# A change to a kernel

A Trainium2 kernel in raw Bass. Each change is traced through the code before it is run; then its result is given, and at the end why.

## The inputs

From the reference program:

~~~python
kernel_name = 'mk_adaln_ffn_d2_seqx_r4_a31d63'
~~~

The reference program's inputs, by name, type and shape:

~~~text
x: float32 [32, 64, 1024]
itok_B_0_15: int32 [32]
L0_cond_weights: float32 [16, 64, 64]
L0_ffn_w12: float32 [2048, 1024]
L0_ffn_b12: float32 [2048]
L0_ffn_w3: float32 [1024, 1024]
L0_ffn_b3: float32 [1024]
L1_cond_W: float32 [1024, 1024]
L1_cond_lora_A: float32 [16, 1024, 16]
L1_cond_lora_B: float32 [16, 16, 1024]
L1_ffn_W_org: float32 [1024, 1024]
L1_ffn_lora_down: float32 [8, 1024, 64]
L1_ffn_lora_up: float32 [8, 64, 1024]
L1_ffn_lora_keys: float32 [8, 128]
L1_ffn_Wq: float32 [128, 1024]
~~~

## The kernel

This version passes the check below. Parts that the changes do not touch are left out, as marked.

~~~python
from contextlib import ExitStack
import concourse.bass as bass
from concourse import mybir
from concourse.alu_op_type import AluOpType as ALU
F32 = mybir.dt.float32
F32R = mybir.dt.float32r
I32 = mybir.dt.int32
ACT = mybir.ActivationFunctionType
AX_X = mybir.AxisListType.X
P = 128
B, S, D = 32, 64, 1024
K = D // P
HALVES = 2
TOK = B * S // HALVES
TN = 512
TILES = TOK // TN
BT = TN // S
BH = TOK // S
PAIRS = BH // 2
RANK = 16
E, ER = 8, 64
KE = E * ER // P
NCOND = 16
KEY = 128
SCORE_SCALE = 1.0 / (S * KEY ** 0.5)
PRODUCTS = 7
IN_X = (0, 2, 3, 4)
TO_BLOCK = (0, 0, 2, 3, 1, 3, 2)
W11, W12, W21, W22, WE = range(5)
W_OF = (W11, W21, WE, W11, W22, W12, W21)
KINDS = ("up0", "up1", "down", "lin", "expin", "base", "expup")
STAGES = [(h, kind) for h in range(HALVES) for kind in KINDS]
NSTAGE = len(STAGES)
NPAIR = {"expup": 2}
NGROUP = {"expin": 2}
LAST = NSTAGE * PRODUCTS - 1
def np_of(s):
    return NPAIR.get(STAGES[s][1], 4)
def ng_of(s):
    return NGROUP.get(STAGES[s][1], 4)
def stage_of(h, kind):
    return h * len(KINDS) + KINDS.index(kind)
def phase_of(h, kind, i):
    return stage_of(h, kind) * PRODUCTS + i
def groups_of(s, j):
    n = ng_of(s) // 2
    return range(j * n, (j + 1) * n)
def act_first(n):
    s, i = divmod(n, PRODUCTS)
    kind = STAGES[s][1]
    if kind in ("up0", "up1"):
        if i in (0, 2, 3):
            return [("snap", n, 0)] if i != 2 else [("snap", n, 0)] + [("silu", n - 1, g) for g in groups_of(s, 1)]
    if kind in ("lin", "expin") and i in (0, 2, 3, 4):
        return [("snap", n, 0)]
    return []
def act_second(n):
    s, i = divmod(n, PRODUCTS)
    kind = STAGES[s][1]
    if kind in ("up0", "up1"):
# ... lines 61 to 66 left out
    if kind in ("lin", "expin") and i in (0, 2, 3, 4):
        return [("snap", n, 1)]
    return []
def dve_part(n, j):
    s, i = divmod(n, PRODUCTS)
    kind = STAGES[s][1]
    if kind in ("up0", "up1"):
        if i in (1, 5, 6):
            return [("add", n, j)]
        return [("gate", n, g) for g in groups_of(s, j)] if i == 4 else []
    if kind == "down":
        return [("add", n, j)] if i in (0, 2, 3) else [("addb", n, g) for g in groups_of(s, j)]
    if kind in ("lin", "expin"):
        return [("add", n, j)] if i in (1, 5, 6) else []
    return [("add", n, j)]
def dve_post(n):
    s, i = divmod(n, PRODUCTS)
    kind = STAGES[s][1]
    if kind in ("up0", "up1") and i == 6:
        return [("gate", n, g) for g in range(ng_of(s))]
    if kind == "expin":
        return {4: [("scale", n, 0)], 5: [("scale", n, 1)], 6: [("scale", n, 3), ("scale", n, 2)]}.get(i, [])
    return []
GROUP_AT, SNAP_AT, SUM_AT = {}, {}, {}
# ... lines 91 to 97 left out
def group_end(n):
    return GROUP_AT[n, ng_of(n // PRODUCTS) - 1]
def t_at(n, j):
    return 2 * n + j + 1
S_ORDER = {"S1": 1, "S2": 2, "S4": 3, "S3": 4}
def s_at(s, name):
    return 4 * s + S_ORDER[name]
T_ORDER = ("T1", "T2", "T3", "T4")
def tmade_at(s, name, j):
    k = T_ORDER.index(name)
    return 8 * s + (2 * j + k + 1 if k < 2 else 5 + 2 * (k - 2) + j)
def build(nc, x_pairs, x_t, idx, cond_t, b_upgate, b_down, lora_a, lora_b, keys_t, wq_t,
          w_up0, w_up1, w_down, w_lin, w_expin, w_base, w_expup, out_t):
    w_dram = {"up0": w_up0, "up1": w_up1, "down": w_down, "lin": w_lin, "expin": w_expin,
              "base": w_base, "expup": w_expup}
    with ExitStack() as ctx:
        def sb(name, shape, dt=F32):
            return ctx.enter_context(nc.sbuf_tensor(name, shape, dt))
        def sem(name):
            return ctx.enter_context(nc.semaphore(name))
        r = sb("r", [P, 10, 4 * TN])
        s_hi, s_lo = sb("s_hi", [P, 2, 4 * TN], F32R), sb("s_lo", [P, 2, 4 * TN], F32R)
        t_hi, t_lo = sb("t_hi", [P, 2, 16 * P], F32R), sb("t_lo", [P, 2, 16 * P], F32R)
        w = sb("w", [P, 5, 16 * P])
        st = sb("st", [P, 2, 4 * TN])
        cond_sb = sb("cond_sb", [P, NCOND, S])
        mix = sb("mix", [P, PAIRS, P])
        xr = sb("xr", [P, TILES, TN])
        wq_sb = sb("wq_sb", [P, K * KEY])
        idx_sb = sb("idx_sb", [1, B], I32)
        b_up_sb = sb("b_up_sb", [P, 2 * K])
        b_dn_sb = sb("b_dn_sb", [P, K])
        keys_sb = sb("keys_sb", [P, E])
        mask = sb("mask", [P, BT])
        ident = sb("ident", [BH, BH])
        y_sum = sb("y_sum", [P, K, BH])
        q_sb = sb("q_sb", [P, BH])
        smax, sbias = sb("smax", [BH, 1]), sb("sbias", [BH, 1])
        ssum, sinv = sb("ssum", [BH, 1]), sb("sinv", [BH, 1])
        sexp = sb("sexp", [BH, E])
        coef_rows = sb("coef_rows", [BH, E, ER])
        coef = sb("coef", [P, KE, BH])
        banks = ctx.enter_context(nc.psum_tensor("banks", [P, 8, TN], F32))
        router = banks[:, 7, :]
        lora_b_sb = r[:, 8, :].rearrange("p (t m) -> p t m", t=TILES)
        lora_a_sb = r[:, 9, :].rearrange("p (t k c) -> p t k c", t=TILES, k=K)
        a_raw = xr[:, :, :].rearrange("p t n -> p (t n)")
        idx_loaded = sem("idx_loaded")
        cond_loaded = sem("cond_loaded")
        small_loaded = sem("small_loaded")
        wq_loaded = sem("wq_loaded")
        mix_zeroed = sem("mix_zeroed")
        consts_made = sem("consts_made")
        mix_made = [sem("mix_made0"), sem("mix_made1"), sem("mix_made2")]
        x_loaded = [sem(f"x_loaded{c}") for c in range(4)]
        mixed_full = sem("mixed_full")
        mixed_copied = sem("mixed_copied")
        w_loaded = [sem(f"w_loaded{b}") for b in range(4)]
        t_made = sem("t_made")
        t_hi_done, t_ready = sem("t_hi_done"), sem("t_ready")
        s_made = sem("s_made")
        s_hi_done, s_ready = sem("s_hi_done"), sem("s_ready")
        group_done = sem("group_done")
        snapped, summed = sem("snapped"), sem("summed")
        xres_loaded = [sem(f"xres_loaded{b}") for b in range(4)]
        a_gathered, b_gathered = sem("a_gathered"), sem("b_gathered")
        a_laid = sem("a_laid")
        b_diffed = sem("b_diffed")
        xr_full, xr_ready = sem("xr_full"), sem("xr_ready")
        y_summed = sem("y_summed")
        q_full, q_copied = sem("q_full"), sem("q_copied")
        scores_full = sem("scores_full")
        max_done, bias_done, exp_done = sem("max_done"), sem("bias_done"), sem("exp_done")
        inv_done, rows_done = sem("inv_done"), sem("rows_done")
        coef_full, coef_ready = sem("coef_full"), sem("coef_ready")
        stored = [sem(f"stored{b}") for b in range(4)]
        def first_block(h, own):
            return (0 if h == 0 else 4) if own else (4 if h == 0 else 0)
        def act_blocks(s):
            h, kind = STAGES[s]
            if kind == "expup":
                return [r[:, 8 + b // 2, (b % 2) * 2 * TN:(b % 2 + 1) * 2 * TN] for b in range(4)]
            base = first_block(h, kind in ("up0", "up1", "lin"))
            return [r[:, base + b, :] for b in range(4)]
        def out_blocks(s):
            h, kind = STAGES[s]
            p, q = first_block(h, True), first_block(h, False)
            if kind in ("up0", "up1"):
                sub = int(kind[2])
                return [r[:, q + sub, :], None, r[:, q + 2 + sub, :], r[:, 8, :]]
            if kind == "lin":
                return [r[:, q + b, :] for b in range(4)]
            if kind == "expin":
                return [r[:, 8 + b // 2, (b % 2) * 2 * TN:(b % 2 + 1) * 2 * TN] for b in range(4)]
            return [r[:, p + b, :] for b in range(4)]
        def bank_of(n, g):
            return g if n % PRODUCTS in IN_X else 4 + g
        def half_banks(n, j):
            s = n // PRODUCTS
            g = groups_of(s, j)
            return banks[:, bank_of(n, g[0]):bank_of(n, g[-1]) + 1, :].rearrange("p b m -> p (b m)")
        def half_block(n, j, b=None):
            s, i = divmod(n, PRODUCTS)
            size = ng_of(s) // 2 * TN
            return out_blocks(s)[TO_BLOCK[i] if b is None else b][:, j * size:(j + 1) * size]
        def group_block(n, g, b=None):
            s, i = divmod(n, PRODUCTS)
            return out_blocks(s)[TO_BLOCK[i] if b is None else b][:, g * TN:(g + 1) * TN]
        def t_range(n, j):
            s = n // PRODUCTS
            size = ng_of(s) * np_of(s) * P // 2
            return slice(j * size, (j + 1) * size)
        def s_range(n):
            return slice(0, np_of(n // PRODUCTS) * TN)
        def s_source(n):
            s, i = divmod(n, PRODUCTS)
            a = act_blocks(s)
            return (a[0], a[1], st[:, 1, s_range(n)], st[:, 0, s_range(n)], st[:, 1, s_range(n)],
                    st[:, 0, s_range(n)], a[3])[i]
        def wait_block(eng, s, b):
            h, kind = STAGES[s]
            if kind in ("up0", "up1"):
                eng.wait_ge(mixed_copied, h * PAIRS + (PAIRS // 2 if b < 2 else PAIRS))
            elif kind == "down":
                made = phase_of(h, "up0" if b % 2 == 0 else "up1", 4 if b < 2 else 6)
                eng.wait_ge(summed, SUM_AT["gate", made, 3])
            elif kind == "lin":
                eng.wait_ge(summed, SUM_AT["addb", phase_of(h, "down", (1, 4, 6, 5)[b]), 3])
            elif kind in ("expin", "base"):
                made = phase_of(h, "lin", (1, 4, 6, 5)[b])
                if b == 1:
                    eng.wait_ge(snapped, SNAP_AT["snap", made, 1])
                else:
                    eng.wait_ge(summed, SUM_AT["add", made, 1])
            else:
                eng.wait_ge(summed, SUM_AT["scale", phase_of(h, "expin", (4, 5, 6, 6)[b]), b])
        def wait_taken(eng, n, g):
            s, i = divmod(n, PRODUCTS)
            j = 0 if g in groups_of(s, 0) else 1
            for what in (("snap", n, j),):
                if what in SNAP_AT:
                    eng.wait_ge(snapped, SNAP_AT[what])
            for what in (("add", n, j), ("addb", n, g), ("gate", n, g)):
                if what in SUM_AT and not (what[0] == "gate" and i == 6):
                    eng.wait_ge(summed, SUM_AT[what])
        def make_mixing(eng, copy, half, blocks):
            with eng.Fori(0, PAIRS // 2) as i:
                for parity, j in blocks:
                    rows = slice(j * S, (j + 1) * S)
                    v = eng.value_load(idx_sb[0:1, bass.ds(i * 4 + (half * BH + parity * 2 + j), 1)],
                                       min_val=0, max_val=NCOND - 1)
                    eng.wait_ge(cond_loaded, 32)
                    copy(mix[rows, bass.ds(i * 2 + parity, 1), rows].rearrange("p a m -> p (a m)"),
                         cond_sb[rows, bass.ds(v, 1), :].rearrange("p a m -> p (a m)")).then_inc(
                        mix_made[j * (1 + parity)], 1)
        def sync_engine(sp):
            sp.dma_start(idx_sb[:, :], idx).then_inc(idx_loaded, 16)
            def load_w(s, b):
                n = s * PRODUCTS
                if s > 0:
                    last = {W11: 3, W22: 4, W12: 5, W21: 6}[b]
                    sp.wait_ge(t_ready, t_at(n - PRODUCTS + last, 1))
                if s > 0 and b == W22:
                    sp.wait_ge(t_made, tmade_at(s - 1, "T3", 1))
                sp.dma_start(w[:, b, 0:ng_of(s) * np_of(s) * P], w_dram[STAGES[s][1]][b]).then_inc(w_loaded[b], 16)
            def load_x(h, c):
                if c >= 4:
                    sp.wait_ge(mixed_full, h * PAIRS + c - 3)
                elif h > 0:
                    sp.wait_ge(s_ready, phase_of(h - 1, "expup", 5 if c < 2 else 4) + 1)
                sp.dma_start(st[:, c % 4 // 2, c % 2 * D:(c % 2 + 1) * D], x_pairs[h * PAIRS + c]).then_inc(
                    x_loaded[c % 4], 16)
            def load_xres(h, b):
                up = stage_of(h, "up1")
                if b == 3:
                    sp.wait_ge(s_ready, up * PRODUCTS + 6 + 1)
                else:
                    sp.wait_ge(s_made, s_at(up, "S4" if b == 1 else "S3"))
                m, t = b % 2, b // 2
                src = x_t[m * 4:(m + 1) * 4, :, h * TOK + t * TN:h * TOK + (t + 1) * TN]
                sp.dma_start(r[:, first_block(h, True) + b, :].rearrange("p (k n) -> p k n", n=TN),
                             src.rearrange("k p n -> p k n")).then_inc(xres_loaded[b], 16)
            def gather_a(h, t):
                if h + t > 0:
                    sp.wait_ge(a_laid, h * TILES + t)
                if h > 0 and t == 0:
                    sp.wait_ge(group_done, group_end(phase_of(h - 1, "lin", 6)))
                with sp.Fori(0, BT) as b:
                    v = sp.value_load(idx_sb[0:1, bass.ds(b + (h * BH + t * BT), 1)], min_val=0, max_val=NCOND - 1)
                    sp.dma_start(a_raw[:, bass.ds(b * P, P)], lora_a[v]).then_inc(a_gathered, 16)
            def gather_b(h):
                sp.wait_ge(summed, SUM_AT["gate", phase_of(h, "up1", 6), 3])
                for b in range(BH):
                    v = sp.value_load(idx_sb[0:1, h * BH + b:h * BH + b + 1], min_val=0, max_val=NCOND - 1)
                    rows = slice(b % BT * RANK, (b % BT + 1) * RANK)
                    sp.dma_start(lora_b_sb[rows, b // BT, :], lora_b[v]).then_inc(b_gathered, 16)
            load_x(0, 0)
            load_x(0, 1)
# ... lines 296 to 332 left out
        def pool_engine(pool):
            pool.wait_ge(idx_loaded, 16)
            make_mixing(pool, pool.tensor_copy, 0, [(0, 0), (1, 0)])
            for dst, src in ((b_up_sb, b_upgate), (b_dn_sb, b_down), (keys_sb, keys_t)):
                pool.dma_start(dst[:, :], src).then_inc(small_loaded, 16)
            pool.memset(mask[:, :], 1.0).then_inc(consts_made, 1)
            pool.memset(ident[:, :], 0.0).then_inc(consts_made, 1)
            pool.wait_ge(consts_made, 2)
            pool.affine_select(out=mask[:, :], in_=mask[:, :], compare_op=ALU.is_ge, fill=0.0, base=0,
                               pattern=[[-RANK, BT]], channel_multiplier=1).then_inc(consts_made, 1)
            pool.wait_ge(consts_made, 3)
            pool.affine_select(out=mask[:, :], in_=mask[:, :], compare_op=ALU.is_ge, fill=0.0, base=RANK - 1,
                               pattern=[[RANK, BT]], channel_multiplier=-1).then_inc(consts_made, 1)
            pool.affine_select(out=ident[:, :], in_=ident[:, :], compare_op=ALU.not_equal, fill=1.0, base=0,
                               pattern=[[-1, BH]], channel_multiplier=1).then_inc(consts_made, 1)
            for s in range(NSTAGE):
                h, kind = STAGES[s]
# ... lines 350 to 353 left out
                if kind == "down" and h + 1 < HALVES:
                    pool.wait_ge(mixed_full, (h + 1) * PAIRS)
                    make_mixing(pool, pool.tensor_copy, h + 1, [(0, 0), (1, 0)])
                    pool.wait_ge(mix_made[0], (h + 2) * PAIRS)
                    make_mixing(pool, pool.tensor_copy, h + 1, [(0, 1), (1, 1)])
                    for parity in range(2):
                        pool.wait_ge(mix_made[1 + parity], (h + 2) * (PAIRS // 2))
        def tensor_engine(pe):
            def product(out, n, g, p, start, stop):
                slot, at = n % 2, (g * np_of(n // PRODUCTS) + p) * P
                w_hi, w_lo = t_hi[:, slot, at:at + P], t_lo[:, slot, at:at + P]
                x_hi, x_lo = s_hi[:, slot, p * TN:(p + 1) * TN], s_lo[:, slot, p * TN:(p + 1) * TN]
                pe.matmul(out, w_hi, x_hi, start=start, stop=False, skip_group_check=True)
                pe.matmul(out, w_hi, x_lo, start=False, stop=False, skip_group_check=True)
                return pe.matmul(out, w_lo, x_hi, start=False, stop=stop, skip_group_check=True)
            def wait_bank_free(n, g):
                s, i = divmod(n, PRODUCTS)
                h, kind = STAGES[s]
                if kind == "up0" and i < 2:
                    pe.wait_ge(mixed_copied, h * PAIRS + (5, 7)[i] + g // 2)
                elif kind == "expin" and i == 0 or kind == "base" and i == 0 and g < 2:
                    wait_taken(pe, n - PRODUCTS + 4, g)
                elif i == 0 and kind == "base":
                    wait_taken(pe, n - 2 * PRODUCTS + 4, g)
                elif i == 0:
                    wait_taken(pe, n - PRODUCTS + 4, g)
                elif i == 1 and kind == "lin":
                    wait_taken(pe, n - PRODUCTS + 5, g)
                    if g in (0, 3):
                        pe.wait_ge(xr_ready, h * TILES + (1 if g == 0 else 2))
                elif i == 1 and kind == "base" and g >= 2:
                    wait_taken(pe, n - 2 * PRODUCTS + 5, g)
                    pe.wait_ge(coef_ready, h + 1)
                elif i == 1:
                    wait_taken(pe, n - PRODUCTS + 5, g)
                else:
                    wait_taken(pe, n - {2: 2, 3: 1, 4: 1, 5: 4, 6: 1}[i], g)
            def lora_out(n, g, start, stop):
                i = n % PRODUCTS
                t, col = (1 if i >= 5 else 0), (g if i in (1, 6) else 4 + g) * P
                return pe.matmul(banks[:, bank_of(n, g), :], lora_b_sb[:, t, col:col + P], xr[:, t, :],
                                 start=start, stop=stop, skip_group_check=True)
            def lora_in(h, t, bank):
                s = stage_of(h, "lin")
                pe.wait_ge(a_laid, h * TILES + t + 1)
                wait_taken(pe, s * PRODUCTS - 1, bank - 4)
                for b in (2 * t, 2 * t + 1):
                    wait_block(pe, s, b)
                for k in range(K):
                    x1 = act_blocks(s)[2 * t + k // 4][:, k % 4 * TN:(k % 4 + 1) * TN]
                    last = pe.matmul(banks[:, bank, :], lora_a_sb[:, t, k, :], x1, start=(k == 0), stop=(k == K - 1))
                last.then_inc(xr_full, 1)
            def mixing(h):
                for c in range(PAIRS):
                    bank = 2 * (c % 4)
                    pe.wait_ge(mix_made[0], h * PAIRS + c + 1)
                    pe.wait_ge(mix_made[1 + c % 2], h * (PAIRS // 2) + c // 2 + 1)
                    pe.wait_ge(x_loaded[c % 4], (h * 2 + c // 4 + 1) * 16)
                    if c >= 4:
                        pe.wait_ge(mixed_copied, h * PAIRS + c - 3)
                    elif h > 0:
                        for g in (bank % 4, bank % 4 + 1):
                            wait_taken(pe, phase_of(h - 1, "expup", 4 if bank < 4 else 6), g)
                    out = banks[:, bank:bank + 2, :].rearrange("p a (k m) -> p (a k) m", m=P)
                    x_c = st[:, c % 4 // 2, c % 2 * D:(c % 2 + 1) * D]
                    for k in range(K):
                        last = pe.matmul(out[:, k, :], x_c[:, k * P:(k + 1) * P], mix[:, c, :], start=True, stop=True)
                    last.then_inc(mixed_full, 1)
            def route(h, i):
                if i == 1:
                    pe.wait_ge(wq_loaded, 16)
                    pe.wait_ge(y_summed, (h + 1) * 4)
                    wait_taken(pe, phase_of(h, "lin", 6), 3)
                    for k in range(K):
                        last = pe.matmul(router[:, 0:BH], wq_sb[:, k * P:(k + 1) * P], y_sum[:, k, :],
                                         start=(k == 0), stop=(k == K - 1))
                    last.then_inc(q_full, 1)
                if i == 2:
                    pe.wait_ge(q_copied, h + 1)
                    pe.wait_ge(small_loaded, 48)
                    pe.matmul(router[0:BH, 32:32 + E], q_sb[:, :], keys_sb[:, :],
                              start=True, stop=True).then_inc(scores_full, 1)
                if i == 4:
                    pe.wait_ge(rows_done, h + 1)
                    pe.wait_ge(consts_made, 5)
                    for k in range(KE):
                        rows = coef_rows[:, 2 * k:2 * k + 2, :].rearrange("b e r -> b (e r)")
                        last = pe.matmul(router[:, 64 + k * BH:64 + (k + 1) * BH], rows, ident[:, :],
                                         start=True, stop=True)
                    last.then_inc(coef_full, 1)
            pe.wait_ge(mix_zeroed, 2)
            for n in range(LAST + 1):
                s, i = divmod(n, PRODUCTS)
                h, kind = STAGES[s]
                if kind == "up0" and i == 0:
                    mixing(h)
                if kind == "lin" and i < 2:
                    lora_in(h, i, (4, 7)[i])
                for g in range(ng_of(s)):
                    pe.wait_ge(s_ready, n + 1)
                    pe.wait_ge(t_ready, t_at(n, 0 if g in groups_of(s, 0) else 1))
                    if s > 0 or i > 1 or kind == "up0":
                        wait_bank_free(n, g)
                    out = banks[:, bank_of(n, g), :]
                    lora = kind == "lin" and i in (1, 4, 5, 6)
                    for p in range(np_of(s)):
                        end = p == np_of(s) - 1 and not lora
                        last = product(out, n, g, p, i in (0, 1, 5) and p == 0, end)
                    if lora:
                        pe.wait_ge(xr_ready, h * TILES + (2 if i >= 5 else 1))
                        pe.wait_ge(b_gathered, (h + 1) * BH * 16)
                        if i == 6:
                            pe.wait_ge(b_diffed, h + 1)
                        last = lora_out(n, g, False, True)
                    last.then_inc(group_done, 1)
                if kind == "expin":
                    route(h, i)
        def scalar_engine(act):
            for j in range(2):
                act.dma_start(cond_sb[j * S:(j + 1) * S, :, :], cond_t).then_inc(cond_loaded, 16)
            act.wait_ge(idx_loaded, 16)
            make_mixing(act, act.copy, 0, [(1, 1)])
            def s_split(n):
                s, i = divmod(n, PRODUCTS)
                if n >= 2:
                    act.wait_ge(group_done, group_end(n - 2))
                if i in (0, 1, 6):
                    wait_block(act, s, {0: 0, 1: 1, 6: 3}[i])
                else:
                    act.wait_ge(s_made, s_at(s, {2: "S2", 3: "S1", 4: "S4", 5: "S3"}[i]))
                act.copy(s_hi[:, n % 2, s_range(n)], s_source(n)).then_inc(s_hi_done, 1)
            def t_split(n):
                s, i = divmod(n, PRODUCTS)
                for j in range(2):
                    if n >= 2:
                        act.wait_ge(group_done, group_end(n - 2))
                    if i in (0, 1, 4):
                        act.wait_ge(w_loaded[W_OF[i]], (s + 1) * 16)
                    else:
                        act.wait_ge(t_made, tmade_at(s, {2: "T2", 3: "T1", 5: "T3", 6: "T4"}[i], j))
                    cols = t_range(n, j)
                    act.copy(t_hi[:, n % 2, cols], w[:, W_OF[i], cols]).then_inc(t_hi_done, 1)
            def take(whats):
                for op, n, at in whats:
                    s, i = divmod(n, PRODUCTS)
                    h, kind = STAGES[s]
                    if op == "snap":
                        act.wait_ge(group_done, GROUP_AT[n, groups_of(s, at)[-1]])
                        if kind == "up0" and h > 0 and i in (0, 2):
                            act.wait_ge(stored[TO_BLOCK[i] // 2 * 2], 32)
                        if kind == "up1" and h > 0 and i in (0, 2):
                            act.wait_ge(stored[TO_BLOCK[i] // 2 * 2 + 1], 32)
                        if kind == "up1" and i == 3:
                            act.wait_ge(summed, SUM_AT["gate", n - PRODUCTS + 3, 3])
                        act.copy(half_block(n, at), half_banks(n, at)).then_inc(snapped, 1)
                    else:
                        sub, j = int(kind[2]), (0 if at in groups_of(s, 0) else 1)
                        act.wait_ge(small_loaded, 48)
                        act.wait_ge(summed, SUM_AT["add", n, j])
                        m = sub * 4 + at
                        act.activation(group_block(n, at), group_block(n, at), ACT.Silu,
                                       bias=b_up_sb[:, m:m + 1]).then_inc(snapped, 1)
            def mixing(h):
                for c in range(PAIRS):
                    t = c // (PAIRS // 2)
                    act.wait_ge(mixed_full, h * PAIRS + c + 1)
                    base = first_block(h, True) + 2 * t
                    dst = r[:, base:base + 2, :].rearrange("p a (k n) -> p (a k) n", n=TN)
                    src = banks[:, 2 * (c % 4):2 * (c % 4) + 2, :].rearrange("p a (k m) -> p (a k) m", m=P)
                    act.copy(dst[:, :, c % 4 * P:(c % 4 + 1) * P], src).then_inc(mixed_copied, 1)
                    if c == PAIRS // 2 - 1:
                        s_split(phase_of(h, "up0", 0))
            def lay_a(h, t):
                act.wait_ge(a_gathered, (h * TILES + t + 1) * BT * 16)
                if h > 0 and t == 0:
                    act.wait_ge(group_done, group_end(phase_of(h - 1, "expup", 6)))
                act.copy(lora_a_sb[:, t, :, :].rearrange("p k (b c) -> p k b c", c=RANK),
                         a_raw.rearrange("p (b k c) -> p k b c", k=K, c=RANK)).then_inc(a_laid, 1)
            def store(h, b, j):
                act.wait_ge(summed, SUM_AT["add", phase_of(h, "expup", (1, 4, 6, 5)[b]), j])
                m, t = b % 2, b // 2
                k = m * 4 + 2 * j
                dst = out_t[k:k + 2, :, h * TOK + t * TN:h * TOK + (t + 1) * TN].rearrange("k p n -> p k n")
                src = r[:, first_block(h, True) + b, j * 2 * TN:(j + 1) * 2 * TN].rearrange("p (k n) -> p k n", n=TN)
                act.dma_start(dst, src).then_inc(stored[b], 16)
            t_split(0)
            mixing(0)
            for n in range(LAST + 1):
                s, i = divmod(n, PRODUCTS)
                h, kind = STAGES[s]
                if n > 0:
                    take(act_second(n - 1))
# ... lines 546 to 560 left out
                        store(h, b, 0)
                        store(h, b, 1)
                    if i == 6:
                        store(h, 2, 0)
                        store(h, 2, 1)
                        if h + 1 < HALVES:
                            mixing(h + 1)
            for b in range(4):
                act.wait_ge(stored[b], HALVES * 2 * 16)
        def vector_engine(dve):
            def lo(out, value, hi):
                return dve.tensor_tensor(out, value, hi.bitcast(F32), ALU.subtract)
            dve.memset(mix[0:S, :, S:P], 0.0).then_inc(mix_zeroed, 1)
            dve.memset(mix[S:P, :, 0:S], 0.0).then_inc(mix_zeroed, 1)
            dve.wait_ge(idx_loaded, 16)
            make_mixing(dve, dve.tensor_copy, 0, [(0, 1)])
            def s_split(n):
                dve.wait_ge(s_hi_done, n + 1)
                lo(s_lo[:, n % 2, s_range(n)], s_source(n), s_hi[:, n % 2, s_range(n)]).then_inc(s_ready, 1)
            def t_split(n):
                for j in range(2):
                    cols = t_range(n, j)
                    dve.wait_ge(t_hi_done, t_at(n, j))
                    lo(t_lo[:, n % 2, cols], w[:, W_OF[n % PRODUCTS], cols],
                       t_hi[:, n % 2, cols]).then_inc(t_ready, 1)
            def t_sums(s, i):
                n = s * PRODUCTS
                for j in range(2):
                    cols = t_range(n, j)
                    if i == 0:
                        dve.wait_ge(w_loaded[W12], (s + 1) * 16)
                        dve.wait_ge(t_ready, t_at(n, j))
                        dve.tensor_tensor(w[:, W11, cols], w[:, W12, cols], w[:, W11, cols],
                                          ALU.subtract).then_inc(t_made, 1)
                        dve.wait_ge(w_loaded[W22], (s + 1) * 16)
# ... lines 596 to 609 left out
            def s_sum(s, name):
                a, n = act_blocks(s), s * PRODUCTS
                lower, upper = st[:, 0, s_range(n)], st[:, 1, s_range(n)]
                if name == "S1":
# ... lines 614 to 617 left out
                    if STAGES[s][1] == "up0":
                        dve.wait_ge(mixed_full, (STAGES[s][0] + 1) * PAIRS)
                    dve.tensor_tensor(lower, a[2], a[3], ALU.add).then_inc(s_made, 1)
                elif name == "S2":
                    wait_block(dve, s, 0)
# ... lines 623 to 631 left out
            def take(whats):
                for op, n, at in whats:
                    s, i = divmod(n, PRODUCTS)
                    h, kind = STAGES[s]
                    if op == "add":
                        dve.wait_ge(group_done, GROUP_AT[n, groups_of(s, at)[-1]])
                        if kind in ("up0", "up1", "lin", "expin"):
                            dve.wait_ge(snapped, SNAP_AT["snap", n - {1: 1, 5: 2, 6: 4}[i], at])
                        elif kind == "down":
                            dve.wait_ge(xres_loaded[TO_BLOCK[i]], (h + 1) * 16)
                        elif i in (1, 5, 6):
                            dve.wait_ge(summed, SUM_AT["add", n - {1: 1, 5: 2, 6: 4}[i], at])
                        dve.tensor_tensor(half_block(n, at), half_banks(n, at), half_block(n, at),
                                          ALU.add).then_inc(summed, 1)
                    elif op == "addb":
                        j = 0 if at in groups_of(s, 0) else 1
                        dve.wait_ge(group_done, GROUP_AT[n, at])
                        if i == 4:
                            dve.wait_ge(xres_loaded[1], (h + 1) * 16)
                            dve.wait_ge(small_loaded, 48)
                        else:
                            dve.wait_ge(summed, SUM_AT["add", n - {1: 1, 5: 2, 6: 4}[i], j])
                            dve.wait_ge(small_loaded, 48)
                        m = TO_BLOCK[i] % 2 * 4 + at
                        dve.scalar_tensor_tensor(out=group_block(n, at), in0=banks[:, bank_of(n, at), :],
                                                 scalar=b_dn_sb[:, m:m + 1], in1=group_block(n, at),
                                                 op0=ALU.add, op1=ALU.add).then_inc(summed, 1)
                    elif op == "gate":
                        sub = int(kind[2])
                        m = K + sub * 4 + at
                        if i == 4:
                            dve.wait_ge(group_done, GROUP_AT[n, at])
                            dve.wait_ge(snapped, SNAP_AT["silu", n - 3, at])
                            up, gate = banks[:, bank_of(n, at), :], group_block(n, at, 0)
                        else:
                            j = 0 if at in groups_of(s, 0) else 1
                            dve.wait_ge(snapped, SNAP_AT["silu", n, at])
                            dve.wait_ge(summed, SUM_AT["add", n - 1, j])
                            up, gate = group_block(n, at, 3), group_block(n, at, 2)
                        dve.wait_ge(small_loaded, 48)
                        dve.scalar_tensor_tensor(out=gate, in0=up, scalar=b_up_sb[:, m:m + 1], in1=gate,
                                                 op0=ALU.add, op1=ALU.mult).then_inc(summed, 1)
                    else:
                        dve.wait_ge(coef_ready, h + 1)
                        made = n // PRODUCTS * PRODUCTS + (1, 4, 6, 5)[at]
                        if at == 1:
                            dve.wait_ge(snapped, SNAP_AT["snap", made, 1])
                        else:
                            dve.wait_ge(summed, SUM_AT["add", made, 1])
                        t, m = at // 2, at % 2
                        block = out_blocks(s)[at].rearrange("p (k b n) -> p k b n", k=2, n=S)
                        by = coef[:, 2 * m:2 * m + 2, t * BT:(t + 1) * BT].unsqueeze(3).to_broadcast([P, 2, BT, S])
                        dve.tensor_tensor(block, block, by, ALU.mult).then_inc(summed, 1)
            def mask_xr(h, t, bank):
                dve.wait_ge(consts_made, 5)
                dve.wait_ge(xr_full, h * TILES + t + 1)
                dve.tensor_tensor(xr[:, t, :].rearrange("p (b n) -> p b n", n=S),
                                  banks[:, bank, :].rearrange("p (b n) -> p b n", n=S),
                                  mask[:, :].unsqueeze(2).to_broadcast([P, BT, S]), ALU.mult).then_inc(xr_ready, 1)
            def sum_y(s, b):
                wait_block(dve, s, b)
                t, m = b // 2, b % 2
                dve.tensor_reduce(y_sum[:, m * 4:(m + 1) * 4, t * BT:(t + 1) * BT],
                                  act_blocks(s)[b].rearrange("p (k b n) -> p k b n", k=4, n=S),
                                  AX_X, ALU.add).then_inc(y_summed, 1)
            def route(h, i):
                if i == 2:
                    dve.wait_ge(q_full, h + 1)
                    dve.tensor_copy(q_sb[:, :], router[:, 0:BH]).then_inc(q_copied, 1)
                if i == 3:
                    dve.wait_ge(scores_full, h + 1)
                    dve.reduce_max(smax[:, :], router[0:BH, 32:32 + E], AX_X).then_inc(max_done, 1)
                    dve.wait_ge(max_done, h + 1)
                    dve.tensor_scalar(sbias[:, :], smax[:, :], -SCORE_SCALE, None, ALU.mult).then_inc(bias_done, 1)
                if i == 4:
                    dve.wait_ge(exp_done, h + 1)
                    dve.reciprocal(sinv[:, :], ssum[:, :]).then_inc(inv_done, 1)
                    dve.wait_ge(inv_done, h + 1)
                    dve.tensor_scalar(coef_rows[:, :, :], sexp[:, :].unsqueeze(2).to_broadcast([BH, E, ER]),
                                      sinv[:, :], None, ALU.mult).then_inc(rows_done, 1)
                if i == 5:
                    dve.wait_ge(coef_full, h + 1)
                    dve.tensor_copy(coef[:, :, :].rearrange("p k b -> p (k b)"),
                                    router[:, 64:64 + KE * BH]).then_inc(coef_ready, 1)
            t_split(0)
            s_split(0)
            for n in range(LAST + 1):
                s, i = divmod(n, PRODUCTS)
                h, kind = STAGES[s]
                if n > 0 and not (kind == "up0" and i == 0):
                    take(dve_part(n - 1, 1))
                if kind == "expin":
                    route(h, i)
                if i in (2, 3):
                    s_sum(s, "S4" if i == 2 else "S3")
                if kind == "lin" and i == 0:
                    mask_xr(h, 0, 4)
                if n < LAST:
                    if (n + 1) % (len(KINDS) * PRODUCTS):
                        s_split(n + 1)
                    t_split(n + 1)
                if kind == "lin" and i == 1:
                    mask_xr(h, 1, 7)
                if n > 0:
                    take(dve_post(n - 1))
                if (kind == "lin" and i in (2, 5, 6)) or (kind == "expin" and i == 0):
                    sum_y(stage_of(h, "expin"), {2: 0, 5: 1, 6: 3, 0: 2}[i])
                if i < 3:
# ... lines 740 to 750 left out
            def _(sp):
                sync_engine(sp)
            @block.gpsimd
            def _(pool):
                pool_engine(pool)
            @block.tensor
            def _(pe):
                tensor_engine(pe)
            @block.scalar
            def _(act):
                scalar_engine(act)
            @block.vector
            def _(dve):
                vector_engine(dve)
def kernel(x, itok_B_0_15, L0_cond_weights, L0_ffn_w12, L0_ffn_b12, L0_ffn_w3, L0_ffn_b3,
# ... lines 766 to 770 left out
    def blocks(wt, pairs, groups):
        wt = np.asarray(wt).reshape(2, pairs, P, 2, groups, P)
        return wt.transpose(0, 3, 2, 4, 1, 5).reshape(4, P, groups * pairs * P)
# ... lines 774 to 798 left out
    args = {name: nc.dram_tensor(name + "_in", a.shape, mybir.dt.from_np(a.dtype), kind="ExternalInput").ap()
            for name, a in ins.items()}
    out_t = nc.dram_tensor("out_t", (K, P, B * S), F32, kind="ExternalOutput").ap()
# ... lines 802 to 806 left out
~~~

## The check

Each version is built for the chip and then run in the instruction-level simulator with its race detector on. The run must end, and the outputs must be finite and agree with the reference within bounds. A version can fail by a data race, a semaphore race, a deadlock, NaN or inf, wrong values, a read of memory that it has not written, or a refusal by the build. The simulator fills memory that was never written with NaN and refuses most reads of bytes that still belong to an earlier tile.

## Change 1, to the kernel above

~~~diff
--- before.py
+++ after.py
@@ -121,14 +121,16 @@
         w = sb("w", [P, 5, 16 * P])
         st = sb("st", [P, 2, 4 * TN])
         cond_sb = sb("cond_sb", [P, NCOND, S])
-        mix = sb("mix", [P, PAIRS, P])
-        xr = sb("xr", [P, TILES, TN])
+        mix = sb("mix", [P, PAIRS, S])
+        xr = sb("xr", [P, TILES, 2 * P])
+        a_rows = sb("a_rows", [P, BT, P])
         wq_sb = sb("wq_sb", [P, K * KEY])
         idx_sb = sb("idx_sb", [1, B], I32)
         b_up_sb = sb("b_up_sb", [P, 2 * K])
         b_dn_sb = sb("b_dn_sb", [P, K])
         keys_sb = sb("keys_sb", [P, E])
         mask = sb("mask", [P, BT])
+        half_mask = sb("half_mask", [P, 4])
         ident = sb("ident", [BH, BH])
         y_sum = sb("y_sum", [P, K, BH])
         q_sb = sb("q_sb", [P, BH])
@@ -141,13 +143,12 @@
         router = banks[:, 7, :]
         lora_b_sb = r[:, 8, :].rearrange("p (t m) -> p t m", t=TILES)
         lora_a_sb = r[:, 9, :].rearrange("p (t k c) -> p t k c", t=TILES, k=K)
-        a_raw = xr[:, :, :].rearrange("p t n -> p (t n)")
+        a_raw = a_rows[:, :, :].rearrange("p b n -> p (b n)")
         idx_loaded = sem("idx_loaded")
         cond_loaded = sem("cond_loaded")
         small_loaded = sem("small_loaded")
         wq_loaded = sem("wq_loaded")
-        mix_zeroed = sem("mix_zeroed")
-        consts_made = sem("consts_made")
+        consts_made, masks_made = sem("consts_made"), sem("masks_made")
         mix_made = [sem("mix_made0"), sem("mix_made1"), sem("mix_made2")]
         x_loaded = [sem(f"x_loaded{c}") for c in range(4)]
         mixed_full = sem("mixed_full")
@@ -164,6 +165,7 @@
         a_laid = sem("a_laid")
         b_diffed = sem("b_diffed")
         xr_full, xr_ready = sem("xr_full"), sem("xr_ready")
+        lora_crossed = sem("lora_crossed")
         y_summed = sem("y_summed")
         q_full, q_copied = sem("q_full"), sem("q_copied")
         scores_full = sem("scores_full")
@@ -247,7 +249,7 @@
                     v = eng.value_load(idx_sb[0:1, bass.ds(i * 4 + (half * BH + parity * 2 + j), 1)],
                                        min_val=0, max_val=NCOND - 1)
                     eng.wait_ge(cond_loaded, 32)
-                    copy(mix[rows, bass.ds(i * 2 + parity, 1), rows].rearrange("p a m -> p (a m)"),
+                    copy(mix[rows, bass.ds(i * 2 + parity, 1), :].rearrange("p a m -> p (a m)"),
                          cond_sb[rows, bass.ds(v, 1), :].rearrange("p a m -> p (a m)")).then_inc(
                         mix_made[j * (1 + parity)], 1)
         def sync_engine(sp):
@@ -388,11 +390,21 @@
                     wait_taken(pe, n - PRODUCTS + 5, g)
                 else:
                     wait_taken(pe, n - {2: 2, 3: 1, 4: 1, 5: 4, 6: 1}[i], g)
-            def lora_out(n, g, start, stop):
-                i = n % PRODUCTS
-                t, col = (1 if i >= 5 else 0), (g if i in (1, 6) else 4 + g) * P
-                return pe.matmul(banks[:, bank_of(n, g), :], lora_b_sb[:, t, col:col + P], xr[:, t, :],
-                                 start=start, stop=stop, skip_group_check=True)
+            def lora_out(n, pair):
+                s, i = divmod(n, PRODUCTS)
+                t = 1 if i >= 5 else 0
+                for turn in range(2):
+                    if turn == 1:
+                        pe.wait_ge(lora_crossed, 2 * (4 * STAGES[s][0] + (1, 4, 5, 6).index(i)) + pair + 1)
+                    for j in range(2):
+                        g, rows = 2 * pair + (turn + j) % 2, slice(64 * j, 64 * (j + 1))
+                        col = (g if i in (1, 6) else 4 + g) * P
+                        last = pe.matmul(banks[:, bank_of(n, g), j * 2 * P:(j + 1) * 2 * P],
+                                         lora_b_sb[rows, t, col:col + P], xr[rows, t, :],
+                                         start=False, stop=False, skip_group_check=True)
+                    if turn == 0:
+                        last.then_inc(lora_crossed, 1)
+                return last
             def lora_in(h, t, bank):
                 s = stage_of(h, "lin")
                 pe.wait_ge(a_laid, h * TILES + t + 1)
@@ -401,7 +413,10 @@
                     wait_block(pe, s, b)
                 for k in range(K):
                     x1 = act_blocks(s)[2 * t + k // 4][:, k % 4 * TN:(k % 4 + 1) * TN]
-                    last = pe.matmul(banks[:, bank, :], lora_a_sb[:, t, k, :], x1, start=(k == 0), stop=(k == K - 1))
+                    for q in range(4):
+                        cols = slice(32 * q, 32 * (q + 1))
+                        last = pe.matmul(banks[cols, bank, 0:P], lora_a_sb[:, t, k, cols], x1[:, q * P:(q + 1) * P],
+                                         start=(k == 0), stop=(k == K - 1), skip_group_check=True)
                 last.then_inc(xr_full, 1)
             def mixing(h):
                 for c in range(PAIRS):
@@ -414,10 +429,12 @@
                     elif h > 0:
                         for g in (bank % 4, bank % 4 + 1):
                             wait_taken(pe, phase_of(h - 1, "expup", 4 if bank < 4 else 6), g)
-                    out = banks[:, bank:bank + 2, :].rearrange("p a (k m) -> p (a k) m", m=P)
                     x_c = st[:, c % 4 // 2, c % 2 * D:(c % 2 + 1) * D]
                     for k in range(K):
-                        last = pe.matmul(out[:, k, :], x_c[:, k * P:(k + 1) * P], mix[:, c, :], start=True, stop=True)
+                        for j in range(2):
+                            rows = slice(j * S, (j + 1) * S)
+                            last = pe.matmul(banks[:, bank + j, k * S:(k + 1) * S], x_c[rows, k * P:(k + 1) * P],
+                                             mix[rows, c, :], start=True, stop=True, skip_group_check=True)
                     last.then_inc(mixed_full, 1)
             def route(h, i):
                 if i == 1:
@@ -441,7 +458,6 @@
                         last = pe.matmul(router[:, 64 + k * BH:64 + (k + 1) * BH], rows, ident[:, :],
                                          start=True, stop=True)
                     last.then_inc(coef_full, 1)
-            pe.wait_ge(mix_zeroed, 2)
             for n in range(LAST + 1):
                 s, i = divmod(n, PRODUCTS)
                 h, kind = STAGES[s]
@@ -449,23 +465,23 @@
                     mixing(h)
                 if kind == "lin" and i < 2:
                     lora_in(h, i, (4, 7)[i])
+                lora = kind == "lin" and i in (1, 4, 5, 6)
                 for g in range(ng_of(s)):
                     pe.wait_ge(s_ready, n + 1)
                     pe.wait_ge(t_ready, t_at(n, 0 if g in groups_of(s, 0) else 1))
                     if s > 0 or i > 1 or kind == "up0":
                         wait_bank_free(n, g)
                     out = banks[:, bank_of(n, g), :]
-                    lora = kind == "lin" and i in (1, 4, 5, 6)
                     for p in range(np_of(s)):
-                        end = p == np_of(s) - 1 and not lora
-                        last = product(out, n, g, p, i in (0, 1, 5) and p == 0, end)
-                    if lora:
+                        last = product(out, n, g, p, i in (0, 1, 5) and p == 0, p == np_of(s) - 1)
+                    if lora and g % 2 == 1:
                         pe.wait_ge(xr_ready, h * TILES + (2 if i >= 5 else 1))
                         pe.wait_ge(b_gathered, (h + 1) * BH * 16)
                         if i == 6:
                             pe.wait_ge(b_diffed, h + 1)
-                        last = lora_out(n, g, False, True)
-                    last.then_inc(group_done, 1)
+                        lora_out(n, g // 2).then_inc(group_done, 2)
+                    elif not lora:
+                        last.then_inc(group_done, 1)
                 if kind == "expin":
                     route(h, i)
         def scalar_engine(act):
@@ -519,8 +535,9 @@
                     act.wait_ge(mixed_full, h * PAIRS + c + 1)
                     base = first_block(h, True) + 2 * t
                     dst = r[:, base:base + 2, :].rearrange("p a (k n) -> p (a k) n", n=TN)
-                    src = banks[:, 2 * (c % 4):2 * (c % 4) + 2, :].rearrange("p a (k m) -> p (a k) m", m=P)
-                    act.copy(dst[:, :, c % 4 * P:(c % 4 + 1) * P], src).then_inc(mixed_copied, 1)
+                    dst = dst[:, :, c % 4 * P:(c % 4 + 1) * P].rearrange("p k (j m) -> p j k m", m=S)
+                    src = banks[:, 2 * (c % 4):2 * (c % 4) + 2, :].rearrange("p j (k m) -> p j k m", m=S)
+                    act.copy(dst, src).then_inc(mixed_copied, 1)
                     if c == PAIRS // 2 - 1:
                         s_split(phase_of(h, "up0", 0))
             def lay_a(h, t):
@@ -570,8 +587,6 @@
         def vector_engine(dve):
             def lo(out, value, hi):
                 return dve.tensor_tensor(out, value, hi.bitcast(F32), ALU.subtract)
-            dve.memset(mix[0:S, :, S:P], 0.0).then_inc(mix_zeroed, 1)
-            dve.memset(mix[S:P, :, 0:S], 0.0).then_inc(mix_zeroed, 1)
             dve.wait_ge(idx_loaded, 16)
             make_mixing(dve, dve.tensor_copy, 0, [(0, 1)])
             def s_split(n):
@@ -683,11 +698,13 @@
                         by = coef[:, 2 * m:2 * m + 2, t * BT:(t + 1) * BT].unsqueeze(3).to_broadcast([P, 2, BT, S])
                         dve.tensor_tensor(block, block, by, ALU.mult).then_inc(summed, 1)
             def mask_xr(h, t, bank):
-                dve.wait_ge(consts_made, 5)
+                dve.wait_ge(masks_made, 1)
                 dve.wait_ge(xr_full, h * TILES + t + 1)
-                dve.tensor_tensor(xr[:, t, :].rearrange("p (b n) -> p b n", n=S),
-                                  banks[:, bank, :].rearrange("p (b n) -> p b n", n=S),
-                                  mask[:, :].unsqueeze(2).to_broadcast([P, BT, S]), ALU.mult).then_inc(xr_ready, 1)
+                rows = banks[:, bank, 0:P].unsqueeze(1).to_broadcast([P, 2, P])
+                dve.tensor_tensor(xr[:, t, :].rearrange("p (q b n) -> p q b n", q=2, b=2),
+                                  rows.rearrange("p q (b n) -> p q b n", b=2),
+                                  half_mask[:, :].rearrange("p (q b) -> p q b", q=2).unsqueeze(3).to_broadcast(
+                                      [P, 2, 2, S]), ALU.mult).then_inc(xr_ready, 1)
             def sum_y(s, b):
                 wait_block(dve, s, b)
                 t, m = b // 2, b % 2
@@ -715,6 +732,9 @@
                                     router[:, 64:64 + KE * BH]).then_inc(coef_ready, 1)
             t_split(0)
             s_split(0)
+            dve.wait_ge(consts_made, 5)
+            dve.tensor_reduce(half_mask[:, :], mask[:, :].rearrange("p (j b) -> p b j", j=2), AX_X,
+                              ALU.add).then_inc(masks_made, 1)
             for n in range(LAST + 1):
                 s, i = divmod(n, PRODUCTS)
                 h, kind = STAGES[s]
~~~

### Trace

1. Hunks in order.
 - Buffers: `mix` [P,8,64], `xr` [P,2,256], new `a_rows` [P,8,128], new `half_mask` [P,4].
 - `a_raw` moves to `a_rows`. `mix_zeroed` goes; `masks_made` and `lora_crossed` come.
 - `make_mixing` writes all 64 columns of its rows.
 - `lora_out` becomes four 64-row matmuls per pair of groups, with `lora_crossed`.
 - `lora_in` becomes 32-column matmuls into four partition quadrants, columns 0:128.
 - PE `mixing` becomes two 64-row matmuls per k, into `bank` and `bank+1`.
 - The PE loop loses the `mix_zeroed` wait, signals `group_done` by 2 per pair in lora phases, and changes `stop`.
 - ACT `mixing` copy is re-addressed. DVE memsets are removed. `mask_xr` uses `half_mask`, which one `tensor_reduce` makes.

2. Space. Bytes per partition: r 81920, s_hi/s_lo 32768, t_hi/t_lo 32768, w 40960, st 16384, cond 4096, mix 2048, xr 2048, a_rows 4096, wq 4096, coef_rows 2048, coef 256, and small ones 992 (idx 128, b_up 64, b_dn 32, keys 32, mask 32, half_mask 16, ident 64, y_sum 512, q_sb 64, four of 4, sexp 32). The total is 224480 against 229376 active. The old total was 224464 (mix 4096 + xr 4096 against 2048 + 2048 + 4096, plus 16 for half_mask). The old version already exceeds 208 KiB and builds, so no such carveout binds here. The growth is 16 bytes.

3. Does removing the zero blocks leave unwritten bytes in `mix`? PE reads `mix[rows, c, :]` with rows 0:64 or 64:128, 64 columns. The copy writes the same rows and all 64 columns. PE still waits `mix_made[0]` ≥ h*8+c+1 and `mix_made[1 + c % 2]` ≥ h*4+c//2+1. For c=0 these are 1 and 1; for c=7, 8 and 4. The off-diagonal zeros have no reader now, so the dropped wait guards nothing. Closed.

4. Row tiles in mixing. j=0 (rows 0–63) always writes `bank`, j=1 (rows 64–127) always `bank+1`. The Trainium skill's PSUM page says different row tiles must not write one bank at the same time; here the banks differ at every k and c. Column range k*64 ends at 512, one bank exactly. Each matmul is `start=True, stop=True`, so clearing bits of other columns loses no data. Bank reuse at c≥4 waits `mixed_copied` ≥ h*8+c-3, as before. `last` is j=1 of k=7, and TensorE matmuls complete in program order, so `mixed_full` covers both halves.

5. ACT copy: dst `p k (j m) -> p j k m` has strides 64, 512, 1; src has strides 512 (bank), 64, 1. Both have shape [128,2,8,64], three free dimensions. Token j*64+m of block k lands in column c%4*128+j*64+m, matching the former layout.

6. `a_rows` is 8*128 = 1024 columns, the same width `a_raw` had. `gather_a` writes b*128 for b=0..7 and `lay_a` reads after `a_gathered`. Can t=1's gather overwrite t=0's rows? It waits `a_laid` ≥ h*2+1. Closed.

7. `lora_in`: quadrant q gets columns 32q..32q+31 of lora_a, samples 2q and 2q+1, against tokens q*128..q*128+127, the same samples. Do four interleaved groups in one bank clear each other at k=0? `start` clears the bank on written quadrants only, and each matmul writes one 32-partition quadrant, so the groups are independent. Different column tiles may share a bank. Output partitions 0/32/64/96 are legal. All 128 partitions of columns 0:128 are written before `xr_full`.

8. `half_mask`: `mask[p,b]`=1 for p//16==b; the sum over j of `mask[p,4j+b]` is 1 where (p//16)%4==b. The `tensor_reduce` follows `consts_made` ≥ 5, which is both memsets and all three selects. Pool makes those after its first `make_mixing`, which waits only on loads, so DVE standing there forms no cycle. `mask_xr` waits `masks_made` ≥ 1.

9. `mask_xr`: for p=80, sample 5, the bank row holds samples 4 and 5. half_mask index is 1, so q=0, b=1: xr[80, 64:128] gets sample 5's tokens. `lora_out` with j=1 places xr columns 64:128 at output 256+64 = 320, sample 5. For p=48, sample 3: index 3, xr columns 192:256, j=0, output 192. Correct. One PSUM input, one SBUF input, three free dimensions: legal for VectorE. The zero-step dimension reads the 128 columns twice.

10. WAR on `xr`: for h=1 the write waits `xr_full`, from a PE matmul issued after every h=0 `lora_out`, and PE completes in order. The chain through `gather_a`'s `group_end(lin 6)` wait also stands. Ordered.

11. `lora_out` row tiles. Turn 0: j=0 to g=2·pair, j=1 to g=2·pair+1. Turn 1 swaps. Could turn 1's j=0 meet turn 0's j=1 in one bank? Between them is `pe.wait_ge(lora_crossed, ...)`. Values: h=0, i=1, pair 0 gives 1; pair 1 gives 2; i=5, pair 0 gives 2*2+1=5, after four earlier calls; h=1, i=6, pair 1 gives 2*7+2=16, the last of 16 calls. Each matches. The increment sits on the second matmul of turn 0, and in-order completion covers the first. The product matmuls before use all 128 rows, hence the rows of both tiles.

12. Accumulation: the four pieces cover g0 and g1 with columns 0:256 and 256:512 once each. Bits are set by `product`, so `start=False` adds. Products now end with `stop=True` before the LoRA adds; `last_mm` has no effect on the chip and `skip_group_check=True` is given. Phases 2–4 already continue after a stop.

13. `group_done` by 2. Totals per phase remain 4 (lin has four groups). The GROUP_AT lines are left out. In lin, snap and add wait on `groups_of(s, at)[-1]`, i.e. g=1 or 3, where the pair's increment lands, and no lin consumer waits for g=0 alone. Can g=1's wait need g=0's signal? `wait_bank_free` looks at earlier phases, and g=0 and g=1 share a half. No cycle. The skill's short rule says compute semaphores go by 1, without saying that 2 is refused; this is residual risk.

14. Operands: lora_b column tops at 7*128+128 = 1024; K=64 starts at partitions 0 or 64; N=256. `b_gathered`, `b_diffed` and `xr_ready` waits precede both groups' LoRA work. In i=1, g=3 still waits for `xr_ready` +2 before it overwrites bank 7.

15. Weighing: no fault was followed to a failure. The riskiest access is turn 1 of `lora_out` into a bank that the other row tile just wrote; `lora_crossed` closes it. The remaining doubts are builder behaviour on an increment of 2 and on the open `stop=False`. The forecast is a pass.

Verdict before the run: it passes the check (chance of passing: 81 in 100).

### Result

The version passed the check. It also gave the right result on a Trainium2 chip.

## Why change 1 passed

A near version failed with a data race:

~~~text
PsumBankConflict: PSUM bank conflict (core 0): PE WRITE(banks) and the earlier PE WRITE(banks) both use PSUM bank 5, partitions 0-31, and nothing orders them: the earlier instruction is PE instruction #1274 and engine PE is only synchronized with PE instructions through #1248. PSUM collision: two Tensor Engine matmuls from different row tiles (stationary operands at SBUF partitions 32 and 0, tiling mode 32x128) write the same PSUM bank quadrant (partitions 0-127 and 0-127) without ordering. The PE array runs different row tiles of one tiling mode concurrently; on trn2 this is NRT error 1004 (PSUM_COLLISION) at 4 or more fp32 columns per matmul and silently wrong sums at 1-2 columns.
[cut]
~~~

From that version to this one (the hunks that bear on the fault; 5 others are left out):

~~~diff
--- before.py
+++ after.py
@@ -166,4 +166,5 @@
         b_diffed = sem("b_diffed")
         xr_full, xr_ready = sem("xr_full"), sem("xr_ready")
+        lora_crossed = sem("lora_crossed")
         y_summed = sem("y_summed")
         q_full, q_copied = sem("q_full"), sem("q_copied")
@@ -390,14 +391,18 @@
                 else:
                     wait_taken(pe, n - {2: 2, 3: 1, 4: 1, 5: 4, 6: 1}[i], g)
-            def lora_out(n):
-                i = n % PRODUCTS
+            def lora_out(n, pair):
+                s, i = divmod(n, PRODUCTS)
                 t = 1 if i >= 5 else 0
-                for turn in range(4):
-                    for q in range(4):
-                        g, rows = (turn + q) % 4, slice(32 * q, 32 * (q + 1))
+                for turn in range(2):
+                    if turn == 1:
+                        pe.wait_ge(lora_crossed, 2 * (4 * STAGES[s][0] + (1, 4, 5, 6).index(i)) + pair + 1)
+                    for j in range(2):
+                        g, rows = 2 * pair + (turn + j) % 2, slice(64 * j, 64 * (j + 1))
                         col = (g if i in (1, 6) else 4 + g) * P
-                        fresh = i in (1, 5) and g >= 2 and turn == 0
-                        last = pe.matmul(banks[:, bank_of(n, g), q * P:(q + 1) * P], lora_b_sb[rows, t, col:col + P],
-                                         xr[rows, t, :], start=fresh, stop=False, skip_group_check=True)
+                        last = pe.matmul(banks[:, bank_of(n, g), j * 2 * P:(j + 1) * 2 * P],
+                                         lora_b_sb[rows, t, col:col + P], xr[rows, t, :],
+                                         start=False, stop=False, skip_group_check=True)
+                    if turn == 0:
+                        last.then_inc(lora_crossed, 1)
                 return last
             def lora_in(h, t, bank):
~~~

The change splits each LoRA output into 64-row matmuls, so two row tiles each write both banks of a group pair. In turn 0, rows 0–63 write bank `2 * pair` of the phase and rows 64–127 write the next one; in turn 1 they swap. Without ordering, turn 1 could meet turn 0's other tile in one bank. What keeps them apart is `pe.wait_ge(lora_crossed, ...)` before turn 1, met by `last.then_inc(lora_crossed, 1)` on the second matmul of turn 0. The wait values run 1 to 16 over 16 calls, one increment each, and TensorE matmuls complete in program order, so both turn-0 writes have landed.

The near version rotated four 32-row tiles over four groups with `g, rows = (turn + q) % 4, slice(32 * q, 32 * (q + 1))` and no wait. Bank 5 in phase 1 is group 1: turn 0 writes it from rows 32–63, turn 1 from rows 0–31. That is likely the pair in the message, which names operands at partitions 32 and 0 and says PE is synchronized only through #1248, before #1274.

The rule, that different row tiles of one tiling mode must not write one bank quadrant unordered, is in the PSUM skill page and in the message.

The trace in hindsight. Step 11 decided the case: it asked whether turn 1 could meet turn 0's other tile in one bank and closed it with the `lora_crossed` wait. Its values recount as 1, 2, 5 and 16. Step 4 made the same check for the mixing matmuls, where the two tiles never share a bank. Step 2's 224480 bytes also recounts. Step 13 rested in part on the left-out `GROUP_AT` lines; the result settles that doubt, together with the `group_done` increment of 2 and the open `stop=False`, since the build, the simulator and the chip run all passed.

To carry over. When a full-height matmul is split into row tiles of one tiling mode whose outputs rotate over the same PSUM banks, list for each turn which tile writes which bank, and look for a semaphore wait on the earlier tile's completion or an explicit drain wherever a different row tile returns to a bank quadrant.
